# Rank-placement PSUM moved to the fold banks, with the x transposes and score matmuls split around the placement matmuls

A Trainium2 kernel in raw Bass, reviewed for correctness before it was run.

## The reference

~~~python
import numpy as np
import jax
import jax.numpy as jnp
def _softmax(x, axis=-1):
    return jax.nn.softmax(x, axis=axis)
def _gelu(x):
    return jax.nn.gelu(x, approximate=True)
def _silu(x):
    return jax.nn.silu(x)
def _sigmoid(x):
    return jax.nn.sigmoid(x)
def _layernorm(x, axis=-1, eps=1e-05):
    m = jnp.mean(x, axis=axis, keepdims=True)
    v = jnp.var(x, axis=axis, keepdims=True)
    return (x - m) / jnp.sqrt(v + eps)
def _scatter_add(tgt, idx, src, axis=0):
    return tgt.at[idx].add(src)
def _segment_sum(src, seg, n):
    return jax.ops.segment_sum(src, seg, n)
kernel_name = 'mk_adj_resnorm_d4_adj_r2_f30623'
def setup_inputs(seed: int=0):
    np.random.seed(seed)
    _w = jnp.asarray
    def _rec_inputs():
        import jax
        import jax.numpy as jnp
        _gk = jax.random.key(seed)
        x = 0.0002279 + 0.9999 * jax.random.normal(jax.random.fold_in(_gk, 1), (4096, 128), jnp.float32)
        _a = jax.random.bernoulli(jax.random.fold_in(_gk, 2), 0.000976562, (4096, 4096))
        adj = _a.astype(jnp.int32)
        return (x, adj)
    x, adj = _rec_inputs()
    def _L0_gnn_setup():
        import jax, jax.numpy as jnp
        import numpy as np
        N, D = (4096, 128)
        key = jax.random.key(seed)
        k1, k2, k3 = jax.random.split(key, 3)
        adj = jax.random.randint(k1, (N, N), 0, 2, dtype=jnp.int32)
        emb = jax.random.normal(k2, (N, D), dtype=jnp.float32)
        attn = jax.random.normal(k3, (2 * D, 1), dtype=jnp.float32)
        return {'adj': adj, 'emb': emb, 'attn': attn}
    _L0_gnn_all = _L0_gnn_setup()
    _L0_gnn_in = {k: v for k, v in _L0_gnn_all.items() if k in ('attn',)}
    del _L0_gnn_all
    def _L1_gnn_setup():
        import jax
        import jax.numpy as jnp
        import numpy as np
        from jax import lax
        N = 4096
        F = 128
        CHUNK = 64
        key = jax.random.key(seed)
        kx, ka = jax.random.split(key)
        X = jax.random.normal(kx, (N, F), dtype=jnp.float32)
        adj = jax.random.randint(ka, (N, N), 0, 2, dtype=jnp.int32)
        return {'X': X, 'adj': adj}
    _L1_gnn_all = _L1_gnn_setup()
    _L1_gnn_in = {k: v for k, v in _L1_gnn_all.items() if k in ()}
    del _L1_gnn_all
    def _L2_gnn_setup():
        import jax, jax.numpy as jnp
        import numpy as np
        from jax import lax
        N = 4096
        D = 128
        CHUNK = 128
        key = jax.random.key(seed)
        k1, k2 = jax.random.split(key)
        x = jax.random.normal(k1, (N, D), dtype=jnp.float32)
        adj = jax.random.randint(k2, (N, N), 0, 2, dtype=jnp.int32)
        return {'x': x, 'adj': adj}
    _L2_gnn_all = _L2_gnn_setup()
    _L2_gnn_in = {k: v for k, v in _L2_gnn_all.items() if k in ()}
    del _L2_gnn_all
    def _L3_gnn_setup():
        import jax, jax.numpy as jnp
        import numpy as np
        NEG_INF = -9000000000000000.0
        ALPHA = 0.2
        key = jax.random.key(seed)
        k1, k2, k3, k4 = jax.random.split(key, 4)
        N, F_in, F_out = (4096, 128, 128)
        x = jax.random.normal(k1, (N, F_in), dtype=jnp.float32)
        adj = jax.random.randint(k2, (N, N), 0, 2, dtype=jnp.int32)
        W = jax.random.normal(k3, (F_in, F_out), dtype=jnp.float32) * (1.0 / np.sqrt(F_in))
        a = jax.random.normal(k4, (2 * F_out, 1), dtype=jnp.float32) * (1.0 / np.sqrt(2 * F_out))
        return {'x': x, 'adj': adj, 'W': W, 'a': a}
    _L3_gnn_all = _L3_gnn_setup()
    _L3_gnn_in = {k: v for k, v in _L3_gnn_all.items() if k in ('W', 'a')}
    del _L3_gnn_all
    return {'x': x, 'adj': adj, 'L0_gnn_attn': _L0_gnn_in['attn'], 'L3_gnn_W': _L3_gnn_in['W'], 'L3_gnn_a': _L3_gnn_in['a']}
def reference(x, adj, L0_gnn_attn, L3_gnn_W, L3_gnn_a):
    import jax
    import jax.numpy as jnp
    def _L0_gnn_ref(adj, emb, attn):
        import jax, jax.numpy as jnp
        import numpy as np
        N, D = (4096, 128)
        d = emb.shape[1]
        s_i = emb @ attn[:d]
        s_j = emb @ attn[d:]
        e = jax.nn.leaky_relu(s_i + s_j.T, negative_slope=0.2)
        neg_inf = jnp.float32(-1000000000.0)
        e = e + jnp.where(adj > 0, jnp.float32(0.0), neg_inf)
        alpha = jax.nn.softmax(e, axis=1)
        return alpha @ emb
    def _L1_gnn_ref(X, adj):
        import jax
        import jax.numpy as jnp
        import numpy as np
        from jax import lax
        N = 4096
        F = 128
        CHUNK = 64
        neg = jnp.finfo(X.dtype).min
        mask = adj != 0
        n, f = X.shape
        def body(_, mrows):
            vals = jnp.max(jnp.where(mrows[:, :, None], X[None, :, :], neg), axis=1)
            has_nbr = jnp.any(mrows, axis=1)
            return (None, jnp.where(has_nbr[:, None], vals, jnp.zeros((), X.dtype)))
        _, out = lax.scan(body, None, mask.reshape(n // CHUNK, CHUNK, n))
        return out.reshape(n, f)
    def _L2_gnn_ref(x, adj):
        import jax, jax.numpy as jnp
        import numpy as np
        from jax import lax
        N = 4096
        D = 128
        CHUNK = 128
        n, d = x.shape
        neg = jnp.finfo(x.dtype).min
        adj_chunks = adj.reshape(n // CHUNK, CHUNK, n)
        def step(carry, a):
            mask = a != 0
            masked = jnp.where(mask[:, :, None], x[None, :, :], neg)
            m = jnp.max(masked, axis=1)
            has_nbr = jnp.any(mask, axis=1)
            out = jnp.where(has_nbr[:, None], m, jnp.zeros((), x.dtype))
            return (carry, out)
        _, out = lax.scan(step, None, adj_chunks)
        return out.reshape(n, d)
    def _L3_gnn_ref(x, adj, W, a):
        import jax, jax.numpy as jnp
        import numpy as np
        NEG_INF = -9000000000000000.0
        ALPHA = 0.2
        h = x @ W
        F_out = h.shape[1]
        a_src = a[:F_out, 0]
        a_dst = a[F_out:, 0]
        s_src = h @ a_src
        s_dst = h @ a_dst
        e = jax.nn.leaky_relu(s_src[:, None] + s_dst[None, :], negative_slope=ALPHA)
        e = jnp.where(adj > 0, e, jnp.float32(NEG_INF))
        attention = jax.nn.softmax(e, axis=1)
        h_prime = attention @ h
        return h_prime
    x = _layernorm(x + _L0_gnn_ref(adj, x, L0_gnn_attn), axis=-1)
    x = _layernorm(x + _L1_gnn_ref(x, adj), axis=-1)
    x = _layernorm(x + _L2_gnn_ref(x, adj), axis=-1)
    x = _layernorm(x + _L3_gnn_ref(x, adj, L3_gnn_W, L3_gnn_a), axis=-1)
    return x
_drawn_inputs = setup_inputs
def setup_inputs(seed=0):
    import zlib
    import numpy as np
    out = dict(_drawn_inputs(seed))
    spreads = {}
    factors = {}
    for name, (base, spread) in spreads.items():
        noise = np.random.default_rng([zlib.crc32(name.encode()), seed]).standard_normal(out[name].shape)
        drawn = base * np.exp(spread * noise) if base else spread * noise
        out[name] = jnp.asarray(drawn.astype(out[name].dtype))
    for name, factor in factors.items():
        out[name] = (out[name] * factor).astype(out[name].dtype)
    return out
~~~

## The kernel before

This version passed the check below.

Parts that the change does not touch are left out, as marked.

~~~python
from contextlib import ExitStack
import concourse.bass as bass
from concourse import mybir
ALU = mybir.AluOpType
ACT = mybir.ActivationFunctionType
AX = mybir.AxisListType
F32 = mybir.dt.float32
BF16 = mybir.dt.bfloat16
I32 = mybir.dt.int32
U32 = mybir.dt.uint32
U16 = mybir.dt.uint16
P = 128
F = 128
N = 4096
T = N // P
SLOTS = 16
FOLDS = 4
FOLDED = N // FOLDS
SEARCHES = 8
KEY_SHIFT = 14
QUAD = 4
QUADS = T // QUAD
EPS = 1e-5
SLOPE = 0.2
MASKED = -1e9
LOWEST = -3.4028234663852886e38
FAR = -1e30
SERVED = [32, 30, 25, 19, 13, 8, 4, 2, 1]
PACKED = SLOTS - len(SERVED)
DEPTH = [sum(n > t for n in SERVED) for t in range(T)]
GATHERS = sum(DEPTH) + 1
_RUNS = [(25, 5), (19, 6), (0, 1), (13, 4), (30, 2), (8, 5), (17, 2), (4, 4), (2, 2), (1, 1)]
GROUPS = []
# ... lines 34 to 37 left out
FIRST = _RUNS.index((0, 1))
assert sorted(t + i for t, n, _, _ in GROUPS for i in range(n)) == list(range(T))
BATCH = 3
# ... lines 41 to 44 left out
LEVELS = SLOTS + 2
STEPS = {0: 15, 1: 7, 2: 7, 3: 16}
C_SDST, C_RANK, C_SSRC, C_DEG, C_NBR, C_ID = F, F + 1, F + 2, F + 3, F + 4, F + 4 + SLOTS
RECORD = C_ID + 1
W0 = F + 4
W3 = F + 2
def gnn_kernel(nc, x, adj, attn, w, a3, out):
    with ExitStack() as ctx:
        def sb(name, shape, dt):
            return ctx.enter_context(nc.sbuf_tensor(name, shape, dt))
        def ps(name, shape, dt=F32):
            return ctx.enter_context(nc.psum_tensor(name, shape, dt))
        def sem(name):
            return ctx.enter_context(nc.semaphore(name))
        table0 = nc.dram_tensor("table0", [N + 1, W0], F32).ap()
        table1 = nc.dram_tensor("table1", [N + 1, F], F32).ap()
        table2 = nc.dram_tensor("table2", [N + 1, F], F32).ap()
        table3 = nc.dram_tensor("table3", [N + 1, W3], F32).ap()
        ranked_dram = nc.dram_tensor("ranked_dram", [N, RECORD], F32).ap()
        dense_dram = [nc.dram_tensor(f"dense_dram{i}", [N, F], F32).ap() for i in range(3)]
        dst_dram = {i: nc.dram_tensor(f"dst_dram{i}", [N], F32).ap() for i in (0, 3)}
# ... lines 66 to 68 left out
        fold_w = sb("fold_w", [P, FOLDS, P], BF16)
        record = sb("record", [P, T, RECORD], F32)
        record_i = record[:, :, :].bitcast(I32)
        ranked = sb("ranked", [P, T, RECORD], F32)
        ranked_i = ranked[:, :, :].bitcast(I32)
# ... lines 74 to 77 left out
        h = big[:, 1, 0:T * W3].rearrange("p (t f) -> p t f", t=T)
        ident = sb("ident", [P, P], F32)
        ones = sb("ones", [P, P], F32)
        attn_cols = sb("attn_cols", [P, 2], F32)
# ... lines 82 to 99 left out
        quad_deg = sb("quad_deg", [P, 3, QUAD], F32)
        minus_level = sb("minus_level", [P, LEVELS + 1, QUAD], F32)
        PAD = QUAD - 1
        onehot = sb("onehot", [P, LEVELS, QUADS * (PAD + QUAD)], BF16)
        onehot_q = onehot[:, :, :].rearrange("p l (q j) -> p l q j", j=PAD + QUAD)
        below = sb("below", [P, LEVELS + 1, QUAD], F32)
        quad_below = sb("quad_below", [P, LEVELS + 1], F32)
        rows_below = sb("rows_below", [P, LEVELS + 1, QUADS + 1], BF16)
        place = sb("place", [P, LEVELS, T], F32)
        rank_f = sb("rank_f", [P, T], F32)
        rank_i = sb("rank_i", [P, T], I32)
        caps = sb("caps", [P, LEVELS - 1], F32)
        over = sb("over", [P, LEVELS + 1], F32)
        packed_rows = sb("packed_rows", [P, 1], F32)
        flag_f = sb("flag_f", [P, 1], F32)
# ... lines 115 to 117 left out
        maxs = max(list_slots(g) * n for g, (_, n, _, _) in enumerate(GROUPS))
        score = sb("score", [P, 2, maxs], F32)
        stat = sb("stat", [P, 8, maxn], F32)
        y = sb("y", [P, 2, maxn, F], F32)
        norm_scale = sb("norm_scale", [P, 2, maxn], F32)
        norm_shift = sb("norm_shift", [P, 2, maxn], F32)
        moments = sb("moments", [P, maxn, 6], F32)
        mean_var = sb("mean_var", [P, maxn, 2], F32)
        pack_start = sb("pack_start", [P, PACKED + 1], F32)
        lane_minus_row = sb("lane_minus_row", [P, P], F32)
        lane_minus_row_t = sb("lane_minus_row_t", [P, P], F32)
        to_lane = sb("to_lane", [P, PACKED, P], F32)
        to_row = sb("to_row", [P, PACKED, P], F32)
        in_part = sb("in_part", [P, 3, PACKED], F32)
        packed_nbr = sb("packed_nbr", [P, PACKED], F32)
        missing = sb("missing", [P, 3, PACKED], F32)
        packed_index = sb("packed_index", [P, 1], I32)
        has_nbr = sb("has_nbr", [P, T], F32)
        no_nbr = sb("no_nbr", [P, T], F32)
        best_dst = sb("best_dst", [P, 2], F32)
        diag = sb("diag", [P, P], F32)
        row_max = sb("row_max", [P, 2, P], F32)
        lone = sb("lone", [P, F], F32)
        lone_sum = sb("lone_sum", [P, 1], F32)
        h_mean = sb("h_mean", [P, F], F32)
        x3_t = sb("x3_t", [P, 2, BATCH * P], F32)
        mean_w = sb("mean_w", [P, P], F32)
        d_adj = [work[:, b * N:(b + 1) * N].bitcast(I32) for b in range(2)]
        d_e = work[:, 2 * N:3 * N]
        d_m = work[:, 3 * N:4 * N]
        d_dst = big[:, 0, 0:N]
        d_xt = big[:, 0, 0:N]
        d_pt = big[:, 1, 0:N]
        d_max_t = big[:, 1, 0:N]
        d_has = ranked[:, :, :].rearrange("p t r -> p (t r)")[:, 0:N]
        d_y = sb("d_y", [P, 2, F], F32)
        d_own = sb("d_own", [P, F], F32)
        d_col = sb("d_col", [P, 8], F32)
        d_mom = sb("d_mom", [P, 6], F32)
        d_mv = sb("d_mv", [P, 2], F32)
        ps_fold = [ps(f"ps_fold{b}", [P, FOLDED]) for b in range(2)]
        ps_tr = [ps_fold[0][:, b * 512:(b + 1) * 512] for b in range(2)]
        ps_mm = [ps_fold[1][:, b * 512:(b + 1) * 512] for b in range(2)]
        ps_small = ps("ps_small", [P, 512])
        ps_acc = ps("ps_acc", [P, 512])
        ps_x = [ps(f"ps_x{b}", [P, 4 * P]) for b in range(2)]
        ps_place = [ps_x[0], ps_x[1], ps_acc]
        ps_below = ps_small[:, 2 * T:2 * T + LEVELS + 1]
        ps_unpack = [ps_x[0], ps_x[1], ps_small[:, 264:512]]
        ps_packed = ps_small[:, 262:263]
        def unpacked_row(k, width):
            return ps_unpack[k // 3][:, (k % 3) * width:(k % 3 + 1) * width]
        adj_loaded = [sem(f"adj_loaded{b}") for b in range(QUAD)]
        masked = sem("masked")
        folded = sem("folded")
        keyed = sem("keyed")
        searched = sem("searched")
        attn_loaded = sem("attn_loaded")
        w_loaded = sem("w_loaded")
        x_loaded = sem("x_loaded")
        pool_made = sem("pool_made")
        x_transposed = sem("x_transposed")
        xt_copied = sem("xt_copied")
        scored = sem("scored")
        score_copied = sem("score_copied")
        w_turned = sem("w_turned")
        wt_copied = sem("wt_copied")
        wa_made = sem("wa_made")
        wa_copied = sem("wa_copied")
        dve_step = sem("dve_step")
        counted = sem("counted")
        ranks_made = sem("ranks_made")
        flag_made = sem("flag_made")
        tops_made = sem("tops_made")
        best_made = sem("best_made")
        empty_written = sem("empty_written")
        table0_written = sem("table0_written")
        scattered = sem("scattered")
        lists_loaded = sem("lists_loaded")
        x_ranked = sem("x_ranked")
        gathered = [sem(f"gathered{g}") for g in range(len(GROUPS))]
        scores_ready = sem("scores_ready")
        exps_ready = sem("exps_ready")
        variance_ready = sem("variance_ready")
        shift_ready = sem("shift_ready")
        deviation_ready = sem("deviation_ready")
        pack_made = sem("pack_made")
        packed = sem("packed")
        packed_ready = sem("packed_ready")
        unpacked = sem("unpacked")
        diag_made = sem("diag_made")
        src_spread = sem("src_spread")
        lone_scored = sem("lone_scored")
# ... lines 211 to 220 left out
        DENSE = {}
        for layer in range(4):
            names = ["x_in", "step", "dev", "var", "stored"]
            if layer in (0, 3):
                names += ["v_ready", "dst_out", "dst_in", "adj", "score", "exp", "turned", "copied", "acc"]
            if layer == 3:
                names += ["x_turned", "x_copied", "h_made"]
# ... lines 228 to 231 left out
        QUAD_STEPS = 29
        POOL_MADE = 15 + (LEVELS - 1) + 2 * FOLDS
# ... lines 234 to 241 left out
        def _(sp):
            for b in range(QUAD):
                sp.dma_start(adj_buf[b], adj[b * P:(b + 1) * P, :]).then_inc(adj_loaded[b], 16)
            with sp.Fori(0, QUADS - 1) as quad:
                for b in range(QUAD):
                    sp.wait_ge(masked, quad * QUAD + (b + 1))
                    sp.dma_start(adj_buf[b], adj[bass.ds(quad * (QUAD * P) + (QUAD + b) * P, P), :]).then_inc(adj_loaded[b], 16)
            sp.dma_start(record[:, :, 0:F], x.rearrange("(t p) f -> p t f", p=P)).then_inc(x_loaded, 16)
            sp.wait_ge(ranks_made, 2)
            sp.wait_ge(score_copied, 1)
            sp.wait_ge(x_loaded, 16)
            sp.dma_start(table0[1:N + 1, :].rearrange("(t p) f -> p t f", p=P),
                         record[:, :, 0:W0]).then_inc(table0_written, 16)
            sp.wait_ge(flag_made, 1)
            big_degree = sp.value_load(flag_i[0:1, 0:1], min_val=0, max_val=64)
# ... lines 257 to 269 left out
            with sp.Else():
                for layer in range(4):
                    d = DENSE[layer]
                    to = out if layer == 3 else dense_dram[layer]
                    if layer:
                        sp.wait_ge(table0_written, 16)
                        sp.wait_ge(DENSE[layer - 1]["stored"], 16 * T)
                        sp.dma_start(record[:, :, 0:F], dense_dram[layer - 1].rearrange("(t p) f -> p t f", p=P)).then_inc(d["x_in"], 16)
                    if layer in (0, 3):
                        sp.wait_ge(d["v_ready"], 1 if layer == 0 else T)
# ... lines 280 to 300 left out
        def _(pool):
# ... lines 302 to 310 left out
            pool.wait_ge(pool_made, made)
            make(nc.gpsimd.affine_select(out=ident[:, :], in_=ones[:, :], pattern=[[1, P]],
                                         compare_op=ALU.is_equal, fill=0.0, base=0, channel_multiplier=-1))
            make(nc.gpsimd.memset(ones_bf[:, :], 1.0))
            pool.wait_ge(pool_made, made)
            make(nc.gpsimd.affine_select(out=low_bf[:, :], in_=ones_bf[:, :], pattern=[[1, P]],
                                         compare_op=ALU.is_gt, fill=0.0, base=0, channel_multiplier=-1))
            make(nc.gpsimd.iota(minus_level[:, :, :], pattern=[[-1, LEVELS + 1], [0, QUAD]], base=0,
                                channel_multiplier=0, allow_small_or_imprecise_dtypes=True))
            make(nc.gpsimd.iota(record_i[:, :, C_ID], pattern=[[P, T]], base=0, channel_multiplier=1))
# ... lines 321 to 331 left out
            make(nc.gpsimd.memset(caps[:, 0:1], 0.0))
            for level in range(1, LEVELS - 1):
                make(nc.gpsimd.memset(caps[:, level:level + 1], float(P * (SERVED[SLOTS - level] if SLOTS - level < len(SERVED) else 1))))
            for k in range(FOLDS):
# ... lines 336 to 346 left out
            with pool.If(big_degree == 0):
                pool.wait_ge(ranks_made, 2)
                pool.wait_ge(score_copied, 1)
                pool.wait_ge(x_loaded, 16)
                for t in range(T):
                    pool.indirect_dma_start(out=ranked_dram, out_offset=bass.IndirectOffsetOnAxis(ap=rank_i[:, t:t + 1], axis=0),
                                            in_=record[:, t, :], in_offset=None).then_inc(scattered, 16)
                pool.wait_ge(lists_loaded, 16)
                pool.wait_ge(table0_written, 16)
# ... lines 356 to 383 left out
        def _(act):
# ... lines 385 to 391 left out
            act.dma_start(table3[0:1, :], empty[:, 3, 0:W3]).then_inc(empty_written, 16)
            def masks(quad, first):
                for b in range(QUAD):
                    act.wait_ge(adj_loaded[b], quad * 16 + 16)
                    if not first:
                        act.wait_ge(folded, quad * QUAD + (b + 1 - QUAD))
                    nc.scalar.activation(mask_buf[b], adj_buf[b].bitcast(U32), ACT.Copy,
# ... lines 399 to 402 left out
            act.wait_ge(w_turned, 1)
            nc.scalar.copy(w_t[:, :], ps_acc[:, 0:F]).then_inc(wt_copied, 1)
            act.wait_ge(wa_made, 1)
            nc.scalar.copy(w_aug[:, F:F + 1], ps_acc[:, P + 1:P + 2])
            nc.scalar.copy(w_aug[:, F + 1:F + 2], ps_acc[:, P:P + 1]).then_inc(wa_copied, 1)
            for q in range(T // 4):
                act.wait_ge(x_transposed, q + 1)
                if q >= 2:
                    act.wait_ge(scored, q - 1)
                nc.scalar.copy(x_t[:, q % 2, :], ps_x[q % 2][:, :]).then_inc(xt_copied, 1)
            act.wait_ge(scored, T // 4)
            scores = ps_small[:, 0:2 * T].rearrange("p (t c) -> p t c", c=2)
            nc.scalar.copy(record[:, :, C_SSRC], scores[:, :, 0])
            nc.scalar.copy(record[:, :, C_SDST], scores[:, :, 1]).then_inc(score_copied, 1)
            act.wait_ge(flag_made, 1)
            big_degree = act.value_load(flag_i[0:1, 0:1], min_val=0, max_val=64)
            with act.If(big_degree == 0):
# ... lines 420 to 422 left out
                G = len(GROUPS)
                def exponential(g, first):
                    values = score[:, g % 2, 0:GROUPS[g][1] * list_slots(g)]
                    act.wait_ge(scores_ready, first + g + 1)
                    nc.scalar.activation(values, values, ACT.Exp).then_inc(exps_ready, 1)
                def root(g, layer):
# ... lines 429 to 435 left out
                    last.then_inc(layer_done[layer], 1)
                def attention(first, layer):
                    for g in range(G):
                        exponential(g, first)
                        root(g, layer)
                act.wait_ge(lone_scored, 1)
# ... lines 442 to 446 left out
                for g in range(G + 1):
                    if g < G:
                        root(g, 2)
                    if g >= 1:
                        for j, t, n in batches[g - 1]:
                            act.wait_ge(x3_turned, j + 1)
                            nc.scalar.copy(x3_t[:, j % 2, 0:n * P], ps_tr[j % 2][:, 0:n * P]).then_inc(x3t_copied, 1)
                            act.wait_ge(h_made, j + 1)
                            nc.scalar.copy(h[:, t:t + n, :], ps_mm[j % 2][:, 0:n * W3].rearrange("p (t f) -> p t f", t=n)).then_inc(h_copied, 1)
                attention(G, 3)
            with act.Else():
                for layer in range(4):
                    d = DENSE[layer]
                    if layer == 3:
                        with act.Fori(0, T) as t:
                            act.wait_ge(d["x_turned"], t + 1)
                            nc.scalar.copy(x3_t[:, 0, 0:P], ps_tr[0][:, 0:P]).then_inc(d["x_copied"], 1)
                            act.wait_ge(d["h_made"], t + 1)
                            nc.scalar.copy(ranked[:, bass.ds(t, 1), 0:F + 1], ps_mm[0][:, 0:F + 1].unsqueeze(1))
                            nc.scalar.copy(ranked[:, bass.ds(t, 1), C_SSRC], ps_mm[0][:, F + 1:F + 2]).then_inc(d["v_ready"], 1)
                    if layer in (0, 3):
                        with act.Fori(0, T) as t:
                            act.wait_ge(d["score"], t + 1)
                            nc.scalar.activation(d_e, d_e, ACT.Exp, bias=d_col[:, 1:2], accum_out=d_col[:, 2:3]).then_inc(d["exp"], 1)
                            for q in range(T // 4):
                                act.wait_ge(d["turned"], t * (T // 4) + (q + 1))
                                nc.scalar.copy(d_pt[:, q * 4 * P:(q + 1) * 4 * P], ps_tr[q % 2][:, :]).then_inc(d["copied"], 1)
                            act.wait_ge(d["var"], t + 1)
                            nc.scalar.activation(d_col[:, 4:5], d_col[:, 3:4], ACT.Sqrt).then_inc(d["dev"], 1)
                    else:
                        for q in range(T // 4):
                            act.wait_ge(d["x_turned"], q + 1)
                            nc.scalar.copy(d_xt[:, q * 4 * P:(q + 1) * 4 * P], ps_tr[q % 2][:, :]).then_inc(d["x_copied"], 1)
                        with act.Fori(0, T) as t:
                            act.wait_ge(d["var"], t + 1)
                            nc.scalar.activation(d_col[:, 4:5], d_col[:, 3:4], ACT.Sqrt).then_inc(d["dev"], 1)
        @block.tensor
        def _(pe):
            pe.wait_ge(pool_made, POOL_MADE)
            def fold(quad, first):
                for b in range(QUAD):
                    pe.wait_ge(masked, quad * QUAD + (b + 1))
                    if not (first and b < 2):
                        pe.wait_ge(keyed, quad * QUAD + (b - 1))
                    for c in range(0, FOLDED, 512):
                        for k in range(FOLDS):
                            last = nc.tensor.matmul(ps_fold[b % 2][:, c:c + 512], fold_w[:, k, :],
                                                    mask_buf[b][:, k * FOLDED + c:k * FOLDED + c + 512],
                                                    start=(k == 0), stop=(k == FOLDS - 1))
                    last.then_inc(folded, 1)
            fold(0, True)
            with pe.Fori(1, QUADS) as quad:
                fold(quad, False)
            pe.wait_ge(w_loaded, 32)
            nc.tensor.transpose(ps_acc[:, 0:F], w_aug[:, 0:F], ident[:, :]).then_inc(w_turned, 1)
            pe.wait_ge(wt_copied, 1)
            nc.tensor.matmul(ps_acc[:, P:P + 2], w_t[:, :], a3_cols[:, :], start=True, stop=True).then_inc(wa_made, 1)
            def score(q):
                pe.wait_ge(xt_copied, q + 1)
                for j in range(4):
                    last = nc.tensor.matmul(ps_small[:, 8 * q + 2 * j:8 * q + 2 * j + 2], x_t[:, q % 2, j * P:(j + 1) * P],
                                            attn_cols[:, :], start=True, stop=True)
                last.then_inc(scored, 1)
            pe.wait_ge(x_loaded, 16)
            pe.wait_ge(attn_loaded, 16)
            for q in range(T // 4):
                if q >= 2:
                    score(q - 2)
                for j in range(4):
                    last = nc.tensor.transpose(ps_x[q % 2][:, j * P:(j + 1) * P], record[:, 4 * q + j, 0:F], ident[:, :])
                last.then_inc(x_transposed, 1)
            score(T // 4 - 2)
            score(T // 4 - 1)
            def places(levels, quads, out):
                shape = [P, len(levels), len(quads), QUAD]
                l0, l1, q0, q1 = levels[0], levels[-1] + 1, quads[0], quads[-1] + 1
                to = out[:, 0:len(levels) * len(quads) * QUAD]
                def tiles(back):
                    return onehot_q[:, l0:l1, q0:q1, PAD - back:PAD - back + QUAD]
                nc.tensor.matmul(to, low_bf[:, :], tiles(0), start=True, stop=False)
                for back in range(1, QUAD):
                    nc.tensor.matmul(to, ones_bf[:, :], tiles(back), start=False, stop=False)
                nc.tensor.matmul(to, ones_bf[:, :], rows_below[:, l0 + 1:l1 + 1, q0:q1].unsqueeze(3).to_broadcast(shape), start=False, stop=False)
                nc.tensor.matmul(to, minus_bf[:, :], rows_below[:, l0:l1, q0:q1].unsqueeze(3).to_broadcast(shape), start=False, stop=False)
                def lower_levels():
                    return nc.tensor.matmul(to, ones_bf[:, :], rows_below[:, l0:l1, QUADS:QUADS + 1].unsqueeze(3).to_broadcast(shape), start=False, stop=True)
                return lower_levels
            half = LEVELS // 2
            pe.wait_ge(score_copied, 1)
            pe.wait_ge(wa_copied, 1)
            pe.wait_ge(xt_copied, T // 4)
            pe.wait_ge(searched, (QUADS - 1) * QUAD_STEPS)
            lower = [places(range(b * half, (b + 1) * half), range(QUADS - 1), ps_place[b]) for b in range(2)]
            pe.wait_ge(searched, QUADS * QUAD_STEPS)
            for last in lower:
                last()
            places(range(LEVELS), range(QUADS - 1, QUADS), ps_place[2])()
            nc.tensor.matmul(ps_below, ones_bf[:, :], rows_below[:, :, QUADS], start=True, stop=True).then_inc(counted, 1)
            pe.wait_ge(flag_made, 1)
            big_degree = pe.value_load(flag_i[0:1, 0:1], min_val=0, max_val=64)
            with pe.If(big_degree == 0):
                pe.wait_ge(pack_made, 1)
                for k in range(PACKED):
                    last = nc.tensor.matmul(ps_packed, to_lane[:, k, :], packed_nbr[:, k:k + 1], start=(k == 0), stop=(k == PACKED - 1))
                last.then_inc(packed, 1)
                def unpack(layer, width):
                    _, _, depth, s0 = GROUPS[FIRST]
                    if layer:
                        pe.wait_ge(layer_done[layer - 1], FIRST + 1)
                    pe.wait_ge(gathered[FIRST], 16 * slots(FIRST) * (layer + 1))
                    for k in range(PACKED):
                        last = nc.tensor.matmul(unpacked_row(k, width), to_row[:, k, :], gat(width, s0 + depth, 1), start=True, stop=True)
                    last.then_inc(unpacked, 1)
                pe.wait_ge(diag_made, 1)
                nc.tensor.matmul(ps_small[:, 128:256], ones[:, :], diag[:, :], start=True, stop=True).then_inc(src_spread, 1)
                pe.wait_ge(lone_exp, 1)
                for t in range(T):
                    nc.tensor.matmul(ps_acc[:, 0:F], weights_t[:, t, :], record[:, t, 0:F], start=(t == 0), stop=(t == T - 1))
                for t in range(T):
                    last = nc.tensor.matmul(ps_small[:, 256:257], weights_t[:, t, :], ones[:, 0:1], start=(t == 0), stop=(t == T - 1))
                last.then_inc(lone_summed, 1)
                unpack(0, W0)
                unpack(1, F)
                def mean(j, t, n):
                    pe.wait_ge(h_copied, j + 1)
                    for i in range(n):
                        last = nc.tensor.matmul(ps_acc[:, 128:128 + F], mean_w[:, :], h[:, t + i, 0:F],
                                                start=(j == 0 and i == 0), stop=(j == batches[-1][-1][0] and i == n - 1))
                    return last
                before = None
                for g in range(len(GROUPS)):
                    if g == FIRST - 1:
                        unpack(2, F)
                    pe.wait_ge(layer_done[2], g + 1)
                    for j, t, n in batches[g]:
                        for i in range(n):
                            last = nc.tensor.transpose(ps_tr[j % 2][:, i * P:(i + 1) * P], ranked[:, t + i, 0:F], ident[:, :])
                        last.then_inc(x3_turned, 1)
                        pe.wait_ge(x3t_copied, j + 1)
                        if j >= 2:
                            pe.wait_ge(h_copied, j - 1)
                        for i in range(n):
                            last = nc.tensor.matmul(ps_mm[j % 2][:, i * W3:(i + 1) * W3], x3_t[:, j % 2, i * P:(i + 1) * P], w_aug[:, :], start=True, stop=True)
                        last.then_inc(h_made, 1)
                        if before:
# ... lines 592 to 595 left out
            with pe.Else():
                for layer in range(4):
# ... lines 598 to 600 left out
                    if layer == 3:
                        for t in range(T):
                            nc.tensor.transpose(ps_tr[0][:, 0:P], record[:, t, 0:F], ident[:, :]).then_inc(d["x_turned"], 1)
                            pe.wait_ge(d["x_copied"], t + 1)
                            nc.tensor.matmul(ps_mm[0][:, 0:W3], x3_t[:, 0, 0:P], w_aug[:, :], start=True, stop=True).then_inc(d["h_made"], 1)
                            pe.wait_ge(d["v_ready"], t + 1)
                    if layer in (0, 3):
                        with pe.Fori(0, T) as t:
                            pe.wait_ge(d["exp"], t + 1)
                            for q in range(T // 4):
                                if q >= 2:
                                    pe.wait_ge(d["copied"], t * (T // 4) + (q - 1))
                                for j in range(4):
                                    c = (4 * q + j) * P
                                    last = nc.tensor.transpose(ps_tr[q % 2][:, j * P:(j + 1) * P], d_e[:, c:c + P], ident[:, :])
                                last.then_inc(d["turned"], 1)
                            pe.wait_ge(d["copied"], t * (T // 4) + T // 4)
                            for j in range(T):
                                last = nc.tensor.matmul(ps_acc[:, 0:F], d_pt[:, j * P:(j + 1) * P], ranked[:, j, 0:F], start=(j == 0), stop=(j == T - 1))
                            last.then_inc(d["acc"], 1)
                            pe.wait_ge(d["step"], t * STEPS[layer] + STEPS[layer])
                    else:
                        for q in range(T // 4):
                            if q >= 2:
                                pe.wait_ge(d["x_copied"], q - 1)
                            for j in range(4):
                                last = nc.tensor.transpose(ps_tr[q % 2][:, j * P:(j + 1) * P], record[:, 4 * q + j, 0:F], ident[:, :])
                            last.then_inc(d["x_turned"], 1)
                        pe.wait_ge(d["maxed"], 1)
                        for t in range(T):
                            nc.tensor.transpose(ps_mm[0][:, 0:P], d_max_t[:, t * P:(t + 1) * P], ident[:, :]).then_inc(d["back"], 1)
                            pe.wait_ge(d["step"], t * STEPS[layer] + STEPS[layer])
        @block.vector
        def _(dve):
            V = nc.vector
# ... lines 636 to 649 left out
            with dve.Fori(0, QUADS) as quad:
# ... lines 651 to 657 left out
                def key(b):
                    dve.wait_ge(folded, quad * QUAD + (b + 1))
                    V.tensor_tensor(key_buf[b], ps_fold[b % 2][:, :], column_w[:, :], ALU.mult).then_inc(keyed, 1)
                def search(b):
                    dve.wait_ge(keyed, quad * QUAD + (b + 1))
                    hold(b, key_buf[b][:, 0:1])
                    part = FOLDED // SEARCHES
# ... lines 665 to 716 left out
                did(V.scalar_tensor_tensor(minus, deg, float(-(SLOTS + 1)), whole_list, ALU.add, ALU.mult))
                did(V.tensor_copy(record[:, bass.ds(quad * QUAD, QUAD), C_DEG], deg)); turned()
                minus_all = minus.unsqueeze(1).to_broadcast([P, LEVELS + 1, QUAD])
                did(V.tensor_tensor(below[:, :, :], minus_all, minus_level[:, :, :], ALU.is_gt))
                did(V.tensor_tensor(onehot[:, :, bass.ds(quad * (PAD + QUAD) + PAD, QUAD)], minus_level[:, 0:LEVELS, :], minus_all[:, 0:LEVELS, :], ALU.is_equal)); turned()
                did(V.tensor_reduce(quad_below[:, :], below[:, :, :], AX.X, ALU.add)); turned()
                did(V.tensor_tensor(rows_below[:, :, bass.ds(quad + 1, 1)], rows_below[:, :, bass.ds(quad, 1)], quad_below[:, :].unsqueeze(2), ALU.add)); turned()
                assert now == QUAD_STEPS, now
            dve.wait_ge(counted, 1)
            half = LEVELS // 2
            place_q = place[:, :, :].rearrange("p l (q j) -> p l q j", j=QUAD)
            for b, (levels, quads) in enumerate([(slice(0, half), slice(0, QUADS - 1)), (slice(half, LEVELS), slice(0, QUADS - 1)),
                                                 (slice(0, LEVELS), slice(QUADS - 1, QUADS))]):
                to = place_q[:, levels, quads, :]
                l, q = to.shape[1], to.shape[2]
                do(V.tensor_tensor(to, ps_place[b][:, 0:l * q * QUAD].rearrange("p (l q j) -> p l q j", l=l, q=q),
                                   onehot_q[:, levels, quads, PAD:], ALU.mult))
            after()
            do(V.tensor_reduce(rank_f[:, :], place[:, :, :].rearrange("p l t -> p t l"), AX.X, ALU.add)); after()
            V.tensor_copy(rank_i[:, :], rank_f[:, :]).then_inc(ranks_made, 1)
            V.tensor_scalar_add(record[:, :, C_RANK], rank_f[:, :], 1.0).then_inc(ranks_made, 1)
            dve.wait_ge(pool_made, POOL_MADE)
            more = slice(2, 2 + PACKED)
            do(V.tensor_reduce(packed_rows[:, :], ps_below[:, more], AX.X, ALU.add))
            do(V.tensor_tensor(over[:, 0:LEVELS - 1], ps_below[:, 1:LEVELS], caps[:, :], ALU.is_gt))
            do(V.tensor_single_scalar(over[:, LEVELS - 1:LEVELS], ps_below[:, LEVELS - 1:LEVELS], float(N - P), op=ALU.is_lt))
            after(steps - 2)
            do(V.tensor_single_scalar(over[:, LEVELS:LEVELS + 1], packed_rows[:, :], float(P), op=ALU.is_gt))
            after()
            do(V.tensor_reduce(flag_f[:, :], over[:, :], AX.X, ALU.add)); after()
            V.tensor_copy(flag_i[:, :], flag_f[:, :]).then_inc(flag_made, 1)
            dve.wait_ge(flag_made, 1)
            dve.wait_ge(score_copied, 1)
            V.tensor_reduce(best_dst[:, 0:1], record[:, :, C_SDST], AX.X, ALU.max).then_inc(tops_made, 1)
            big_degree = dve.value_load(flag_i[0:1, 0:1], min_val=0, max_val=64)
            with dve.If(big_degree == 0):
                LAST = T - 1
# ... lines 754 to 756 left out
                for k in range(PACKED):
                    rows = ps_below[:, PACKED + 1 - k:PACKED + 2 - k]
                    do(V.tensor_tensor(pack_start[:, k + 1:k + 2], pack_start[:, k:k + 1], rows, ALU.add)); after()
                lane = lane_minus_row_t[:, 0:1]
# ... lines 761 to 776 left out
                dve.wait_ge(best_made, 1)
                V.tensor_scalar(diag[:, :], ident[:, :], ranked[:, LAST, C_SSRC:C_SSRC + 1], None, ALU.mult).then_inc(diag_made, 1)
                do(V.tensor_single_scalar(has_nbr[:, :], ranked[:, :, C_DEG], 0.0, op=ALU.is_gt)); after()
                do(V.tensor_scalar(no_nbr[:, :], has_nbr[:, :], -1.0, 1.0, ALU.mult, ALU.add))
# ... lines 781 to 796 left out
                def norm(layer, g):
# ... lines 798 to 809 left out
                    V.scalar_tensor_tensor(norm_shift[:, g % 2, 0:n], mean_var[:, 0:n, 0], -1.0, norm_scale[:, g % 2, 0:n],
                                           ALU.mult, ALU.mult).then_inc(shift_ready, 1)
                def attention(layer, width, s_src, first):
                    def scores(g):
                        t0, n, depth, s0 = GROUPS[g]
# ... lines 815 to 833 left out
                    def weigh(g):
                        t0, n, depth, s0 = GROUPS[g]
                        dve.wait_ge(exps_ready, first + g + 1)
                        rows = gat(width, s0, n * depth).rearrange("p (s f) -> p s f", f=width)[:, :, 0:F]
                        depth = list_slots(g)
# ... lines 839 to 900 left out
            with dve.Else():
                for layer in range(4):
# ... lines 903 to 926 left out
                    if layer in (0, 3):
                        if layer == 0:
                            dve.wait_ge(ranks_made, 2)
                            dve.wait_ge(score_copied, 1)
                            V.tensor_copy(ranked[:, :, 0:W0], record[:, :, 0:W0]).then_inc(d["v_ready"], 1)
                        dve.wait_ge(d["v_ready"], 1 if layer == 0 else T)
                        dve.wait_ge(d["dst_in"], 16)
                        with dve.Fori(0, T) as t:
# ... lines 935 to 945 left out
                            did(V.tensor_reduce(d_col[:, 1:2], d_e, AX.X, ALU.max, negate=True)); turned(t)
                            V.tensor_copy(d_col[:, 7:8], d_col[:, 1:2]).then_inc(d["score"], 1)
                            dve.wait_ge(d["exp"], t + 1)
                            did(V.reciprocal(d_col[:, 7:8], d_col[:, 2:3])); turned(t)
# ... lines 950 to 973 left out
_INS = ["x", "adj", "L0_gnn_attn", "L3_gnn_W", "L3_gnn_a"]
def kernel(**inputs):
# ... lines 976 to 981 left out
    for name in _INS:
        a = _np.ascontiguousarray(inputs[name])
        arrays[f"in_{name}_dram"] = a
        args.append(nc.dram_tensor(f"in_{name}_dram", a.shape, _mybir.dt.from_np(a.dtype), kind="ExternalInput").ap())
    args.append(nc.dram_tensor("out_0_dram", (4096, 128), _mybir.dt.float32, kind="ExternalOutput").ap())
# ... lines 987 to 990 left out
~~~

## The change

The rank computation should no longer wait for the whole chain of x transposes and attention scores. Its PSUM outputs move into the four adjacency-fold banks, which are free once the last keys are built. The tensor engine can then issue the placement matmuls as soon as the search results are ready. The remaining x transposes and score matmuls fill its waiting time and overlap the vector engine's rank work.

~~~diff
--- before.py
+++ after.py
@@ -160,10 +160,10 @@
         ps_mm = [ps_fold[1][:, b * 512:(b + 1) * 512] for b in range(2)]
         ps_small = ps("ps_small", [P, 512])
         ps_acc = ps("ps_acc", [P, 512])
         ps_x = [ps(f"ps_x{b}", [P, 4 * P]) for b in range(2)]
-        ps_place = [ps_x[0], ps_x[1], ps_acc]
-        ps_below = ps_small[:, 2 * T:2 * T + LEVELS + 1]
+        ps_place = [ps_tr[0], ps_tr[1], ps_mm[0]]
+        ps_below = ps_mm[1][:, 0:LEVELS + 1]
         ps_unpack = [ps_x[0], ps_x[1], ps_small[:, 264:512]]
         ps_packed = ps_small[:, 262:263]
         def unpacked_row(k, width):
             return ps_unpack[k // 3][:, (k % 3) * width:(k % 3 + 1) * width]
@@ -508,16 +508,16 @@
                                             attn_cols[:, :], start=True, stop=True)
                 last.then_inc(scored, 1)
             pe.wait_ge(x_loaded, 16)
             pe.wait_ge(attn_loaded, 16)
-            for q in range(T // 4):
-                if q >= 2:
-                    score(q - 2)
-                for j in range(4):
-                    last = nc.tensor.transpose(ps_x[q % 2][:, j * P:(j + 1) * P], record[:, 4 * q + j, 0:F], ident[:, :])
-                last.then_inc(x_transposed, 1)
-            score(T // 4 - 2)
-            score(T // 4 - 1)
+            def x_steps(first, end):
+                for q in range(first, end):
+                    if q >= 2:
+                        score(q - 2)
+                    for j in range(4):
+                        last = nc.tensor.transpose(ps_x[q % 2][:, j * P:(j + 1) * P], record[:, 4 * q + j, 0:F], ident[:, :])
+                    last.then_inc(x_transposed, 1)
+            x_steps(0, 4)
             def places(levels, quads, out):
                 shape = [P, len(levels), len(quads), QUAD]
                 l0, l1, q0, q1 = levels[0], levels[-1] + 1, quads[0], quads[-1] + 1
                 to = out[:, 0:len(levels) * len(quads) * QUAD]
@@ -531,18 +531,20 @@
                 def lower_levels():
                     return nc.tensor.matmul(to, ones_bf[:, :], rows_below[:, l0:l1, QUADS:QUADS + 1].unsqueeze(3).to_broadcast(shape), start=False, stop=True)
                 return lower_levels
             half = LEVELS // 2
-            pe.wait_ge(score_copied, 1)
-            pe.wait_ge(wa_copied, 1)
-            pe.wait_ge(xt_copied, T // 4)
+            pe.wait_ge(keyed, T)
             pe.wait_ge(searched, (QUADS - 1) * QUAD_STEPS)
             lower = [places(range(b * half, (b + 1) * half), range(QUADS - 1), ps_place[b]) for b in range(2)]
+            x_steps(4, 6)
             pe.wait_ge(searched, QUADS * QUAD_STEPS)
             for last in lower:
                 last()
             places(range(LEVELS), range(QUADS - 1, QUADS), ps_place[2])()
             nc.tensor.matmul(ps_below, ones_bf[:, :], rows_below[:, :, QUADS], start=True, stop=True).then_inc(counted, 1)
+            x_steps(6, T // 4)
+            score(T // 4 - 2)
+            score(T // 4 - 1)
             pe.wait_ge(flag_made, 1)
             big_degree = pe.value_load(flag_i[0:1, 0:1], min_val=0, max_val=64)
             with pe.If(big_degree == 0):
                 pe.wait_ge(pack_made, 1)
~~~

## The check

The check is the build for the chip, then a run in the instruction-level simulator with its race detector on. The run must end, and the outputs must be finite and agree with the reference within bounds. The ways it can end:

A. it passes
B. a data race: two accesses to the same memory (SBUF, PSUM or DRAM) that nothing orders, a PSUM bank conflict among them
C. a semaphore race: a wait that different increments can meet, or an increment or clear that is not ordered with a wait and can change what the wait sees
D. deadlock or hang: instructions wait on each other for ever, whether the build finds the cycle, the simulator stops, or the run times out
E. NaN or inf turns up in an output or on the way
F. wrong values: finite, but they differ from the reference by more than the check allows
G. a read of memory that was never written or still holds another tile's data, or an access out of bounds
H. the build refuses the kernel: no space, an operand or instruction that the hardware rules do not allow, or a check of the builder such as low-precision accumulation
I. the chip stops the program with an error

## The review, before the run

**Bank reuse.** This is the main risk. `ps_place` is now `ps_tr[0], ps_tr[1], ps_mm[0]`, and `ps_below` lies in `ps_mm[1]`. Together they cover all four banks of `ps_fold[0]` and `ps_fold[1]`.
- The last readers of the fold data are the vector engine's `key(b)` calls, each of which increments `keyed`. There are 8 trips of 4, so 32 in total.
- `pe.wait_ge(keyed, T)` with T = 32 covers every one. `fold` alone waited only up to 30, so this wait is needed, and it is present.
- The placements take 9·7·4 = 252, 252 and 72 columns, and `ps_below` takes 19. Each fits its own 2 KiB bank.

**Open accumulation groups.** The two `lower` groups stay open across `x_steps(4, 6)`. That code writes only `ps_x[0]`, `ps_x[1]` and `ps_small`. The PSUM page of the Trainium skill says a starting matmul clears written-bits only in its own bank, so the open sums survive until `last()`. The groups sit in different banks even though both belong to `ps_fold[0]`. The third placement and `ps_below` have separate banks too.

**Readers of the placement.** The vector engine waits for `counted`, which is attached to the last of these matmuls. While it reads, the tensor engine runs `x_steps(6, T // 4)` into `ps_x` and `ps_small`, and ACT reads those same banks. No bank is shared with the vector engine. The next writes to `ps_tr` and `ps_mm` come after `layer_done[2]` on the sparse path or after `d["exp"]` in dense layer 0. Both lie behind the vector engine's reads.

**x pipeline counts.**
- `x_steps(0, 4)` issues transposes 0–3 and scores 0–1. ACT can then finish copies 0–3, since q=3 needs `scored` ≥ 2.
- `x_steps(4, 6)` runs scores 2 and 3, needing `xt_copied` 3 and 4, both reachable.
- `x_steps(6, 8)` runs scores 4 and 5; scores 6 and 7 follow.
- The totals are 8 transposes, 8 copies and 8 scores, as before.
- `ps_x[q % 2]` is rewritten only after `score(q - 2)` has waited for the copy out of it.
- ACT stops at q=4 until the search wait clears. The search needs only masks and folds, already issued, so no cycle forms.

**Dropped waits.**
- `xt_copied` 8 is still awaited by `score(7)`, before `unpack` rewrites `ps_x`.
- `wa_copied` is covered because ACT makes the `w_aug` copies before any x copy. The earlier code already relied on ACT order, since the first `w_aug` copy carries no increment. `ps_acc` is next written after `lone_exp` on the sparse path or after `d["exp"]` in dense layer 0.
- `score_copied` is no longer implied by `counted`, `ranks_made` or `flag_made`. SP waits for it before writing `table0`, Pool before its scatter, and the vector engine before `best_dst`.
- The tensor engine next writes `ps_small` after `pack_made`, which the vector engine signals after its own `score_copied` wait.

**New overlap on `record`.** The vector engine's `C_RANK` write (column 129) can now run beside ACT's writes of columns 128 and 130 and the transposes' reads of 0:128. The bytes are disjoint. The passing version already had unordered neighbours of this kind: `C_DEG` writes in quad 7 against the same ACT writes and transposes.

**Build and numerics.** Slicing and rearranging `ps_tr` and `ps_mm` views is already done elsewhere. Each vector instruction shown takes one PSUM operand. The placement and score arithmetic is unchanged. All columns read are written first.

The least trusted place is the set of consumers that used to inherit `score_copied` through `flag_made`, because some of that code is not shown. Every visible one waits directly or through the vector engine.

Chances: A 91%, B 4%, C 1%, D 1%, E 0.5%, F 1%, G 0.5%, H 0.5%, I 0.5%.

Forecast: A

## The result

The version passed the check.

## Which parts matter

Each of these was run through the same check:

- the change without its part at lines 164 to 165 (from `ps_place = [ps_x[0], ps_x[1], ps_acc]`) of the kernel before: failed with a data race ("PsumBankConflict: PSUM bank conflict (core 0): Activation READ(ps_x0) and the earlier PE WRITE(ps_x0) both use PSUM bank 6, partitions 0-31, and nothing orders them: the earlier instruction is PE instruction #288 and engine Activation is only synchronized with PE instructions through #274. Two engines may not access one 2048-byte PSUM bank within the same 32-partition quadrant at the same time, reads included and whether or not their bytes overlap (here partitions 0-127 on PE and 0-127 on Activation): the bank is one single-ported RAM per partition and t")
- the change without its part at lines 535 to 540 (from `pe.wait_ge(score_copied, 1)`) of the kernel before: deadlocked ("DeadlockException: Deadlock detected! / simulate(): machine quiescent with 18 timeline(s) still parked — deadlock: /   core 0 I-110: parked on SemWait { wait: SyncWait { sync_type: semaphore, id: 122, ant_name: Some("ranks_made"), wait_mode: sem_ge_imm, wait_value: Some(2), wait_reg: None }, receive_overhead_ns: 0 }")

## Why

**What the move of banks buys.** The placement outputs used to share `ps_x[0]`, `ps_x[1]` and `ps_acc`, and `ps_below` shared `ps_small`. The old code could do that because it finished the x chain first, with `pe.wait_ge(score_copied, 1)` and `pe.wait_ge(xt_copied, T // 4)`.

The new order starts the placements after `x_steps(0, 4)`. By then the tensor engine has waited only for `xt_copied` ≥ 2, inside `score(1)`. ACT may still be reading x groups 2 and 3 from `ps_x[0]` and `ps_x[1]`.

The run with the old definitions of `ps_place` and `ps_below` failed exactly there: "Activation READ(ps_x0) and the earlier PE WRITE(ps_x0) both use PSUM bank 6". Read from the code, `x_steps(4, 6)` would then also have written its transposes over the open partial sums in `ps_x`.

**What guards the new banks.** The vector engine reads the fold results in `key(b)`, which increments `keyed` 32 times in all. For the last quad, `fold` waits only up to 7·4 + 2 = 30, and `searched` ≥ 203 covers quads 0 to 6 only. The last quad's `key(2)`, which brings `keyed` to 31, reads `ps_fold[0]`, the tile the first two placements overwrite. `pe.wait_ge(keyed, T)` with T = 32 closes this.

By the counts, a bound of 30 would have left that read unordered (not run). In the rank stage, `ps_mm[0]` and `ps_mm[1]` are written only after `searched` ≥ 232, which covers the last quad as well.

**Groups held open.** The first two placement groups stay open across `x_steps(4, 6)`, which writes `ps_x` and `ps_small` only. Each open group has its own bank, with 252 columns, so no other start flag reaches its written-bits. A third group put into `ps_tr[0]` or `ps_tr[1]` with a start flag before `last()` would have cleared those bits (not run).

**Why the old waits had to go.** In the run that kept lines 535 to 540 as they were, by the code, the tensor engine stands at `pe.wait_ge(score_copied, 1)` directly after `x_steps(0, 4)`. It has issued four groups of transposes and two groups of score matmuls. ACT, in its x loop, comes to q = 4 and `act.wait_ge(x_transposed, q + 1)`, which needs 5. Its increment of `score_copied` lies after that loop and after `act.wait_ge(scored, T // 4)`.

So the tensor engine waits for ACT's later copy, while ACT waits for a fifth group of transposes, which the tensor engine cannot issue before its own wait ends. `counted` never fires, the vector engine makes no ranks, and the report shows a wait on `ranks_made` for 2.

In the passing version, the wait on `searched` does not close such a loop. The masks and folds it depends on are issued before the x work on ACT and the tensor engine.

**Consumers after the reordering.** `counted` no longer implies that the scores are copied. SP, Pool and the vector engine each wait on `score_copied` before they use them. The tensor engine rewrites `ps_small` only after `pack_made`, which comes from the vector engine after its own wait. `wa_copied` is covered by the later `xt_copied` waits, since ACT made the `w_aug` copies earlier in its stream.

**Not settled.** The `keyed` wait was never removed alone: the second run also restored three old waits and dropped `x_steps(4, 6)`. For the same reason that run does not test the old waits alone. Without `x_steps(4, 6)`, `score(4)` waits for `xt_copied` ≥ 5 when four transpose groups have been issued, so by the counts that version would hang even without the old waits. The reported wait on `ranks_made` does fit a stop before `counted`, that is, at the old wait. The move of `ps_below` was not tested apart from that of `ps_place`. No run shown says whether the dense branch was executed, or whether the new order is faster.

## On a chip

The simulator pass leaves open the true overlap of the vector engine's reads of the fold banks with the tensor engine's and ACT's work in `ps_x` and `ps_small`, and the speed it is meant to gain. By the bank layout in the code those accesses never share a bank, and the Trainium skill's PSUM page says accesses to different banks run clean on trn2. No chip run is shown.

## The review in hindsight

The forecast of a pass was right. Two steps decided it. One was counting `keyed`: "`fold` alone waited only up to 30, so this wait is needed, and it is present." The other was walking the x pipeline in three pieces and finding that ACT's stop at q=4 closes no cycle. Of the two runs with a part left out, one fails on bank sharing with the x chain and the other hangs in the x pipeline; neither tests the `keyed` count.

The review did not say why the two halves of the change need each other: new waits with old banks race, as the first run shows, and old waits with the new order deadlock, by the code (the second run also lacked `x_steps(4, 6)`). Its "Dropped waits" section shows that the removals are safe, but not that keeping `score_copied` would have hung the kernel. That is an omission in the explanation, and it did not affect the forecast.

## What to carry to other kernels

When work is moved ahead of a pipeline it used to follow, check the buffers and the waits together. Outputs that shared the pipeline's PSUM banks need other banks or waits on the pipeline's last accesses there, and an old wait on the pipeline's end becomes a deadlock if the rest of the pipeline now stands later in the same engine's stream. For the new banks, find the last reader and compare its final semaphore count with the counts already awaited: here 30 was awaited and 32 were produced. Keep every accumulation group that stays open across other work in a bank where no other matmul with a start flag, and no transpose, writes the group's quadrants until the group is closed.
